# A change to a kernel

A Trainium2 kernel in raw Bass. Each change is traced through the code before it is run; then its result is given, and at the end why.

## The inputs

From the reference program:

~~~python
kernel_name = 'mk_xattn_ffn_d1_seqx_r4_2a1544'
~~~

The reference program's inputs, by name, type and shape:

~~~text
x: float32 [16, 100, 512]
ctx_2048: float32 [16, 361, 512]
L0_xattn_Wq: float32 [512, 512]
L0_xattn_bq: float32 [512]
L0_xattn_Wkv: float32 [512, 1024]
L0_xattn_bkv: float32 [1024]
L0_xattn_Wp: float32 [512, 512]
L0_xattn_bp: float32 [512]
L0_ffn_w13: float32 [2816, 512]
L0_ffn_w2: float32 [512, 1408]
L0_ffn_norm_w: float32 [1408]
~~~

## The kernel

This version passes the check below. Parts that the changes do not touch are left out, as marked.

~~~python
from contextlib import ExitStack
import numpy as np
import concourse.bass as bass
from concourse import mybir
F32, BF16, F16 = mybir.dt.float32, mybir.dt.bfloat16, mybir.dt.float16
I8, U8, U16, F32R = mybir.dt.int8, mybir.dt.uint8, mybir.dt.uint16, mybir.dt.float32r
ALU = mybir.AluOpType
ACT = mybir.ActivationFunctionType
X = mybir.AxisListType.X
P = 128
TOK, C, KEYS, H, HD = 1600, 512, 5776, 16, 32
FF = 1408
NK = C // P
NF = FF // P
NT = -(-TOK // P)
LAST = TOK - (NT - 1) * P
FULL = NT - 1
NU = -(-KEYS // P)
ULAST = KEYS - (NU - 1) * P
KP = NU * P
GH = 4
NG = H // GH
GC = GH * HD
PAIRT = 2 * FULL + 1
NA = H // 2 * PAIRT
PHASE = GH // 2 * PAIRT
PARTS = 3
WPARTS = 2
PV_PART = (0, 12, 24, 36, NU)
NPV = len(PV_PART) - 1
VT_LO = (0, 16, 32)
K_CAST, K_SPLIT, K_STORE = 1, 2, 3
LAG = 4
VRING = 4
PAD_SCORE = 1.0e30
CHUNK = 1536
CW = [min(CHUNK, KEYS - c) for c in range(0, KEYS, CHUNK)]
NC_ = len(CW)
ODD_HEAD_AT, EVEN_HEAD_AT = [1, 3, 5, 6, 8], [15, 16, 18, 20, 22]
OUT_AT = 7
NB = 4
BATCH = [list(range(b, min(b + NB, NU))) for b in range(0, NU, NB)]
NBT = len(BATCH)
WSP = 4
WP_AT = (NG - 1) * PHASE - 4
BP_AT = WP_AT + 7
EARLY_W = {0: (NG - 1) * PHASE + 8, 1: NA - PAIRT + 2, 2: NA - PAIRT + 10}
DEEP = 4
FRONT = 4
DONE_CH = (NG - 1) * GC
ROWS_AT = [(NG - 1) * PHASE + 10 + 3 * t for t in range(NT)]
W2_SPLIT = [(0, 4), (4, 8), (8, NF)]
RING = 4
MAGIC = 12582912.0
Q_AFTER = {b: [b] if b < 9 else [] for b in range(NBT)}
Q_AFTER[NBT - 1] = list(range(9, NT))
Q_HEAD = 9
LN255 = float(np.log(255.0))
EPS = 1e-5
F16_UNIT = float(2.0 ** 24)
QSCALE = float(1.0 / np.sqrt(np.float32(HD)))
def plan_units():
    steps, start = {}, 0
    for g in range(1, NG):
        for u in range(NU):
            steps[g, u] = start + u if g > 1 else -1 if u < NB else u - NB - (u - NB) // 7
        start = steps[g, NU - 1] + 7
    return steps
STEP_OF_UNIT = plan_units()
UNITS = {}
for _unit, _step in STEP_OF_UNIT.items():
    UNITS.setdefault(_step, []).append(_unit)
def tile_of(i):
    p, j = divmod(i, PAIRT)
    if j == 2 * FULL:
        return p, [(2 * p, FULL * P, LAST, 0), (2 * p + 1, FULL * P, LAST, LAST)]
    return p, [(2 * p + j // FULL, (j % FULL) * P, P, 0)]
class Chain:
    def __init__(self, eng, sem):
        self.eng, self.sem, self.n = eng, sem, 0
    def mark(self, ins):
        self.n += 1
        ins.then_inc(self.sem, 1)
    def sync(self):
        self.eng.wait_ge(self.sem, self.n)
    def link(self, ins):
        self.mark(ins)
        self.sync()
def build(nc, x, ctxt, ctxl, Wq, bq, Wkv, bkv, Wp, bp, w13T, w2T, norm_w, eye, Qd, Kd, Od, Rd, out):
    ctx = ExitStack()
    with ctx:
        def sb(name, shape, dt):
            return ctx.enter_context(nc.sbuf_tensor(name, shape, dt))
        def sem(name):
            return ctx.enter_context(nc.semaphore(name))
        ident = sb("ident", [P, P], F32)
        ones = sb("ones", [P, P], BF16)
        BK3 = sb("BK3", [P, C], BF16)
        BV = sb("BV", [P, NG], F32)
        SV = sb("SV", [P, NG], F32)
        VMX = sb("VMX", [P, 2, NBT], F32)
        VS3 = sb("VS3", [P, 2, 3], F32)
        SQN = sb("SQN", [P, NT, H], F32)
        SQP = sb("SQP", [P, H // 2], F32)
        ZB = sb("ZB", [P, NA], F32)
        RZ = sb("RZ", [P, NA], F32)
        MN = sb("MN", [P, 2, NC_], F32)
        MS = sb("MS", [P, 2, 1], F32)
        MJ = sb("MJ", [P, NC_], F32)
# ... lines 110 to 116 left out
        def tmp(name, shape, dt, scope=stage):
            return scope.enter_context(nc.sbuf_tensor(name, [P] + shape, dt))[:]
        def ring(name, n, shape, dt, scope=stage):
            return [tmp(f"{name}{r}", shape, dt, scope) for r in range(n)]
        CT = ring("CT", RING, [NK, P], F32)
        KB = ring("KB", 2, [NB, GH, HD + 1], F32)
        VV = ring("VV", 2, [NB * P], F32)
        KI = tmp("KI", [NB, GC], I8)
        KD = tmp("KD", [NB, GC], F32)
        KE = tmp("KE", [NB, GC], F32)
        KS = tmp("KS", [NB, GH, P], BF16)
        VV += [tmp(f"VV{b}", [NB * P], F32) for b in range(2, 5)]
        VB = ring("VB", VRING, [NB * P], BF16)
        WG = tmp("WG", [NK, 2, GC], F32)
        VI = [tmp("VI0", [NU, GC], BF16)]
        KT, QT = [None, None], [None, None]
        for r in (1, 0):
            KT[r], QT[r] = tmp(f"KT{r}", [KEYS], BF16), tmp(f"QT{r}", [NT * P], BF16)
        with ExitStack() as early:
            BK = tmp("BK", [C], F32, early)
            BR = tmp("BR", [C], F32, early)
            BH = tmp("BH", [C], BF16, early)
            BM = tmp("BM", [C], BF16, early)
            BL = tmp("BL", [C], BF16, early)
            BQ = tmp("BQ", [C], F32, early)
        S = ring("S", 2, [KP], F32)
        Pr = ring("Pr", 2, [NU // 2, P, 2], U8)
        PP = ring("PP", 2, [NU // 2, P], U16)
        with ExitStack() as early:
            VF = tmp("VF", [KP], F32, early)
        PT = ring("PT", 2, [NU, P], U16)
        VI.append(tmp("VI1", [NU, GC], BF16))
        with ExitStack() as early:
            WQ = tmp("WQ", [NK, C], F32, early)
            XT = ring("XT", 2, [C], F32, early)
            XN = ring("XN", 2, [C], F32, early)
            XNT = ring("XNT", 2, [NK, P], F32, early)
            QF = tmp("QF", [H, HD], F32, early)
            QS = ring("QS", 2, [H, P], BF16, early)
# ... lines 156 to 158 left out
            VV += [tmp(f"VV{b}", [len(BATCH[b]) * P - (P - ULAST) * (b == NBT - 1)], F32, early) for b in range(5, NBT)]
        with ExitStack() as early:
            OL = ring("OL", 2, [DONE_CH], F32, early)
            XR = ring("XR", 2, [C], F32, early)
            XO = ring("XO", 2, [C], F32, early)
            OT = tmp("OT", [NK - 1, P], F32, early)
        BP, BPT = XO[0], XO[1].bitcast(BF16)[:, 0:C]
        BP3 = BK3[:, :]
        XIF = [tmp("XIF0", [NK, P], F32R)]
        XI = [tmp("XI0", [C], BF16)]
        XB = ring("XB", 2, [C], F32)
        Y = tmp("Y", [C], F32)
        X1 = [tmp("X10", [C], F32)]
        XIT = tmp("XIT", [NK, P], BF16)
        OT3 = tmp("OT3", [P], F32)
        tmp("PADA", [16], F32)
        AO = tmp("AO", [NT, 2, 2 * HD], F32)
# ... lines 176 to 178 left out
        WP = tmp("WP", [NK, C], F32, stage)
# ... lines 180 to 184 left out
        IQF = ring("IQF", 2, [NF, P], F32R, stage)
        WN = tmp("WN", [FF], F32, stage)
        G = tmp("G", [FF], F32, stage)
        GW = tmp("GW", [FF], F32, stage)
        IQ = tmp("IQ", [FF], BF16, stage)
        IQT = tmp("IQT", [NF, P], BF16, stage)
        YO = ring("YO", 2, [C], F32, stage)
# ... lines 192 to 194 left out
        TG = tmp("TG", [FF], F32, stage)
        XIF.append(tmp("XIF1", [NK, P], F32R, stage))
        def halves(k):
            low = 0 if k == 2 else 1
            return W13[:, k, 1 - low, :], W13[:, k, low, :], W13F[:, k, low, :]
        PS = [ctx.enter_context(nc.psum_tensor(f"PS{i}", [P, CHUNK], F32)) for i in range(2)]
        PO = ctx.enter_context(nc.psum_tensor("PO", [P, C], F32))
        PK = ctx.enter_context(nc.psum_tensor("PK", [P, C], F32))
# ... lines 203 to 208 left out
        M = {n: sem(n) for n in names}
# ... lines 210 to 217 left out
        def unit_rows(u):
            return ULAST if u == NU - 1 else P
        def unit_bank(g, u):
            if g == 0 or STEP_OF_UNIT[g, u] < 0:
                return (PO if u % 2 else PK)[:, 0:2 * GC]
            half = g * NU + u - first_of_step(g, u)
            return PK[:, half * 2 * GC:(half + 1) * 2 * GC]
        def rows(t):
            return LAST if t == FULL else P
        def first_of_step(g, u):
            a, b = UNITS[STEP_OF_UNIT[g, u]][0]
            return a * NU + b
        def last_of_step(g, u):
            a, b = UNITS[STEP_OF_UNIT[g, u]][-1]
            return a * NU + b
# ... lines 233 to 242 left out
        def _(sp):
            def load_unit(g, u):
                k = g * NU + u
                n = unit_rows(u)
                if k >= RING:
                    sp.wait_ge(M["s_ku"], k - RING + 1)
                sp.dma_start(CT[k % RING][:, :, 0:n], ctxl if u == NU - 1 else ctxt[u]).then_inc(s_ct[k % RING], 16)
            def store_k(g, b):
                kb, us = g * NBT + b, BATCH[b]
                full = len(us) - (us[-1] == NU - 1)
                sp.wait_ge(M["s_kp"], kb + 1)
                sp.wait_ge(M["s_kh"], kb + 1)
                sp.dma_start(Kd[g, us[0] * P:(us[0] + full) * P].rearrange("(n p) h c -> p n (h c)", p=P),
                             KS[:, 0:full].rearrange("p n h c -> p n (h c)")).then_inc(M["s_kd"], 16)
                if full < len(us):
                    sp.dma_start(Kd[g, KEYS - ULAST:KEYS], KS[0:ULAST, full]).then_inc(M["s_kl"], 16)
            def load_wg(g):
                if g:
                    sp.wait_ge(M["s_ku"], g * NU)
                sp.dma_start(WG[:, :, 0, :], wkv_v[:, :, g * GC:(g + 1) * GC]).then_inc(M["s_wg"], 16)
                sp.dma_start(WG[:, :, 1, :], wkv_v[:, :, C + g * GC:C + (g + 1) * GC]).then_inc(M["s_wg1"], 16)
            def turn_v(g, b):
                kb, us = g * NBT + b, BATCH[b]
                sp.wait_ge(M["s_vg"], kb - NBT + 1)
                if b == 0 and g >= 2:
                    sp.wait_ge(M["s_pv"], PHASE * (g - 1))
                sp.dma_start_transpose(VI[g % 2][:, us[0]:us[-1] + 1, :],
                                       VB[kb % VRING][:, 0:len(us) * P]).then_inc(s_vb[kb % VRING], 16)
            def load_x(t):
                s = M[f"s_x{t % 2}"]
                if t >= 2:
                    sp.wait_ge(M["s_xn"], t - 1)
                if t < FULL:
                    sp.dma_start(XT[t % 2], x_v[t * P:(t + 1) * P, :]).then_inc(s, 16)
                else:
                    for part in range(2):
                        sp.dma_start(XT[t % 2][part * LAST:(part + 1) * LAST, :],
                                     x_v[t * P:TOK, :]).then_inc(s, 16)
# ... lines 281 to 296 left out
            def store_q(t):
                sp.wait_ge(M["s_qs"], t + 1)
                sp.dma_start(Qd[t * P:(t + 1) * P], QS[t % 2]).then_inc(M[f"s_qd{t % 2}"], 16)
            load_wg(0)
            load_unit(0, 0)
            sp.dma_start(BK, bkv[0:C].partition_broadcast(P)).then_inc(M["s_bk"], 16)
            sp.dma_start(ident[:, :], eye).then_inc(M["s_bk"], 16)
            load_x(0)
            for u in range(1, RING):
                load_unit(0, u)
            load_x(1)
            sp.dma_start(WQ, Wq.rearrange("(k p) c -> p k c", p=P)).then_inc(M["s_w"], 16)
            sp.dma_start(BQ, bq.partition_broadcast(P)).then_inc(M["s_w"], 16)
            for g in range(NG):
                sp.dma_start(BV[:, g:g + 1], bkv[C + g * GC:C + (g + 1) * GC].rearrange("(p a) -> p a", a=1)).then_inc(M["s_bv"], 16)
            load_x(2)
            nxt = RING
            for b in range(NBT):
                if b >= 3:
                    store_k(0, b - 3)
                while nxt < min(NU, NB * b + 7):
                    load_unit(0, nxt)
                    nxt += 1
# ... lines 320 to 343 left out
            def store_out(p):
                sp.wait_ge(M["s_nrm"], p + 1)
                sp.dma_start(Od[:, 2 * HD * p:2 * HD * (p + 1)].rearrange("(t p) c -> p t c", p=P),
                             AO[:, :, p % 2, :]).then_inc(M[f"s_ao{p % 2}"], 16)
            def load_rows(t):
                if t == 0:
                    sp.wait_ge(M["s_ao0"], 16 * (H // 4 - 1))
                    sp.wait_ge(M["s_ao1"], 16 * (H // 4 - 1))
                if t >= 2:
                    sp.wait_ge(M["r_tp"], t - 1)
                sp.dma_start(OL[t % 2], Od[t * P:(t + 1) * P, 0:DONE_CH]).then_inc(M[f"r_ol{t % 2}"], 16)
            def load_x_rows(t):
                if t >= 2:
                    sp.wait_ge(M["r_pr"], t - 1)
                sp.dma_start(XR[t % 2][0:rows(t), :], x_v[t * P:t * P + rows(t), :]).then_inc(M[f"r_x{t % 2}"], 16)
            def store_rows(t):
                sp.wait_ge(M["r_xo"], t + 1)
                sp.dma_start(Rd[t * P:t * P + rows(t), :], XO[t % 2][0:rows(t), :]).then_inc(M[f"r_st{t % 2}"], 16)
            def load_base(t):
                sp.wait_ge(M[f"r_st{t % 2}"], 16 * (t // 2 + 1))
                sp.wait_ge(*((M["f_x1"], t - 1) if t >= 2 else (M["r_pr"], NT - 1 + (t == 0))))
                sp.dma_start(XB[t % 2][0:rows(t), :], Rd[t * P:t * P + rows(t), :]).then_inc(M[f"f_xb{t % 2}"], 16)
            def load_w13(k, e):
                cols = slice(e * 2 * FF // WSP, (e + 1) * 2 * FF // WSP)
                sp.dma_start(halves(k)[2][:, cols], w13T[k * P:(k + 1) * P, cols]).then_inc(M[f"f_w{k % 2}"], 16)
            for n, lo in enumerate(VT_LO):
                sp.wait_ge(M["s_vt"], n + 1)
# ... lines 371 to 379 left out
            for i in range(NA):
# ... lines 381 to 392 left out
                    load_x_rows(ROWS_AT.index(i + 1))
                if i - 2 in ROWS_AT:
                    store_rows(ROWS_AT.index(i - 2))
                if 0 <= i - WP_AT < NK:
                    k = i - WP_AT
                    sp.dma_start(WP[:, k, :], Wp[k * P:(k + 1) * P, :]).then_inc(M["f_c"], 16)
                if i == BP_AT:
                    sp.wait_ge(M["s_vg"], (NG - 1) * NBT)
                    sp.dma_start(BP, bp.partition_broadcast(P)).then_inc(M["r_b"], 16)
                for k, first in EARLY_W.items():
                    if 0 <= i - first < WSP:
                        load_w13(k, i - first)
                if j in ODD_HEAD_AT:
                    load_head(2 * p + 1, ODD_HEAD_AT.index(j))
                if j in EVEN_HEAD_AT and p + 1 < H // 2:
# ... lines 408 to 417 left out
                if i == NA - 2:
                    k = NK - 1
                    sp.dma_start(halves(k)[2], w13T[k * P:(k + 1) * P, :]).then_inc(M["f_w1"], 16)
            for s in range(NT + 3):
                if s < NT:
# ... lines 423 to 429 left out
                if s == 0:
# ... lines 431 to 435 left out
                    sp.wait_ge(M["s_un"], NPV * NA)
                    sp.dma_start(WN, norm_w.partition_broadcast(P)).then_inc(M["f_wn"], 16)
                if 0 <= s - 1 < NT:
                    t = s - 1
# ... lines 440 to 452 left out
        def _(pe):
            def unit(g, u, slices=range(NK)):
# ... lines 455 to 465 left out
                for c in slices:
# ... lines 467 to 469 left out
                        else:
                            last = pe.matmul(bank[:, GC:GC + n], WG[:, d, 1, :], CT[k % RING][:, d, 0:n],
                                             start=(d == 0), stop=(d == NK - 1))
                    if c == 1:
                        if k == 0:
                            pe.wait_ge(M["s_b3"], 1)
                        pe.matmul(bank[0:n, 0:GC], ones[:, 0:n], BK3[:, g * GC:(g + 1) * GC], start=False, stop=True)
                if NK - 1 in slices:
                    last.then_inc(M["s_ku"], 1)
            pe.wait_ge(M["cst"], 1)
            def x_transpose(t):
                pe.wait_ge(M["s_xn"], t + 1)
                if t:
                    pe.wait_ge(M["s_tpe"], t)
                for c in range(NK):
                    last = pe.transpose(PS[0][:, c * P:(c + 1) * P], XN[t % 2][:, c * P:(c + 1) * P], ident[:, :])
                last.then_inc(M["s_tp"], 1)
            def query(t):
                pe.wait_ge(M["s_tpe"], t + 1)
                if t == 0:
                    pe.wait_ge(M["s_w"], 16 * 2)
                if t:
                    pe.wait_ge(M["s_qe"], t)
                for c in range(NK):
                    last = pe.matmul(PS[1][:, 0:C], XNT[t % 2][:, c, :], WQ[:, c, :],
                                     start=(c == 0), stop=(c == NK - 1))
                last.then_inc(M["s_q"], 1)
            for b in range(NBT):
                for u in BATCH[b]:
# ... lines 499 to 508 left out
            def scores(i, c):
# ... lines 510 to 520 left out
                for f in range(0, CW[c], 512):
                    w = min(512, CW[c] - f)
                    for h, q0, r, p0 in segs:
                        last = pe.matmul(PS[n % 2][p0:p0 + r, f:f + w], QT[h % 3][0:PARTS * HD, q0:q0 + r],
                                         KT[h % 3][0:PARTS * HD, c * CHUNK + f:c * CHUNK + f + w],
                                         start=True, stop=True)
                last.then_inc(M["s_qk"], 1)
            def values(i, part):
                _, segs = tile_of(i)
                g = i // PHASE
                h = segs[0][0] % GH
                w = HD * len(segs)
                pe.wait_ge(M["s_un"], NPV * i + part + 1)
                if part == 0:
                    if i % PHASE == 0:
# ... lines 536 to 539 left out
                for u in range(*PV_PART[part:part + 2]):
                    last = pe.matmul(PO[:, 0:w], PT[i % 2][:, u, :].bitcast(F16),
                                     VI[g % 2][:, u, h * HD:h * HD + w], start=(u == 0), stop=(u == NU - 1))
                last.then_inc(M["s_pv"] if part == NPV - 1 else M["s_pvp"], 1)
            def rows_turn(t, k):
                if k == 0:
                    pe.wait_ge(M[f"r_ol{t % 2}"], 16 * (t // 2 + 1))
                    pe.wait_ge(*((M["r_xo"], t) if t else (M["s_kve"], NG * NU)))
                last = pe.transpose(PK[:, k * P:(k + 1) * P], OL[t % 2][:, k * P:(k + 1) * P], ident[:, :])
                if k == NK - 2:
                    last.then_inc(M["r_tp"], 1)
            def rows_product(t, piece):
                n, cols = rows(t), slice(piece // NK * (C // 2), (piece // NK + 1) * (C // 2))
# ... lines 553 to 560 left out
                    return
                if piece == NK - 1:
                    if t == 0:
                        pe.wait_ge(M["r_b3"], 1)
                    pe.wait_ge(M[f"r_x{t % 2}"], 16 * (t // 2 + 1))
                pe.matmul(PK[0:n, cols], ident[0:n, 0:n], XR[t % 2][0:n, cols], start=False, stop=False)
                last = pe.matmul(PK[0:n, cols], ones[:, 0:n], BP3[:, cols], start=False, stop=True)
                if piece == 2 * NK - 1:
                    last.then_inc(M["r_pr"], 1)
            def front_turn(t):
                if t == 0:
                    pe.wait_ge(M["s_nr0"], 1)
                pe.wait_ge(*((M["f_x1"], t) if t else (M["r_xo"], NT)))
                pe.transpose(PK[:, 0:P], AO[:, t].rearrange("p a c -> p (a c)"), ident[:, :]).then_inc(M["f_tp"], 1)
            for i in range(NA):
                units = UNITS.get(i, [])
# ... lines 577 to 592 left out
            def transposes(t):
                if t == 2:
                    pe.wait_ge(M["s_pve"], NA)
                if t == FRONT:
                    pe.wait_ge(M["s_nrm"], H // 2)
                pe.wait_ge(M["f_tpe"], t)
                pe.transpose(PO[:, 0:P], AO[:, t].rearrange("p a c -> p (a c)"), ident[:, :]).then_inc(M["f_tp"], 1)
            def expand(t, half):
                n = rows(t)
                XF = XIF[t % 2]
                if half == 0:
                    pe.wait_ge(M["f_xif"], t + 1)
                if t:
                    pe.wait_ge(M["f_g" if half else "f_rl"], t)
                cols = range(0, FF, 512)
                for f, c in [(f, c) for c in range(NK) for f in cols] if t == 0 else [(f, c) for f in cols for c in range(NK)]:
                    w = min(512, FF - f)
                    if t == 0 and half == 0 and f == 0:
                        pe.wait_ge(M["f_lo"], c + 1)
                    for a in range(WPARTS):
                        last = pe.matmul(PS[half][0:n, f:f + w], XF[:, c, 0:n],
                                         W13[:, c, a, half * FF + f:half * FF + f + w],
                                         start=(c == 0 and a == 0), stop=(c == NK - 1 and a == WPARTS - 1))
                last.then_inc(M["f_up" if half else "f_up0"], 1)
            def project(t):
                n = rows(t)
                pe.wait_ge(M["f_tpe"], t + 1)
                if t:
                    pe.wait_ge(M["f_x1"], t)
                if t >= 4:
                    pe.wait_ge(M["f_yo"], t - 3)
                for half in range(0, P, n):
                    last = pe.matmul(PK[0:n, :], OT3[:, half:half + n], WP[:, NK - 1, :], start=(half == 0),
                                     stop=(half + n == P))
                last.then_inc(M["f_pr"], 1)
            def last_values(i):
                for c in range(NPV):
                    values(i, c)
# ... lines 631 to 684 left out
            def k_round(g, b):
                kb, n = g * NBT + b, len(BATCH[b])
                act.wait_ge(M["s_kn"], kb + 1)
                act.activation(KI[:, 0:n, :].rearrange("p n (h d) -> p n h d", d=HD), KB[kb % 2][:, 0:n, :, 0:HD],
                               ACT.Copy, scale=127.0).then_inc(M["s_ki"], 1)
                act.wait_ge(M["s_ki"], kb + 1)
                if kb:
                    act.wait_ge(M["s_kp"], kb)
                act.activation(KE[:, 0:n, :], KI[:, 0:n, :], ACT.Copy).then_inc(M["s_kc"], 1)
            def k_high(g, b):
                kb, n = g * NBT + b, len(BATCH[b])
                if kb:
                    act.wait_ge(M["s_kd"], 16 * kb)
                if b == 0 and g:
                    act.wait_ge(M["s_kl"], 16 * g)
                for a, (full, done) in enumerate(((KD, "s_k6"), (KE, "s_k8"))):
                    act.wait_ge(M[done], kb + 1)
                    top = full[:, 0:n, :].bitcast(BF16).rearrange("p n (h d w) -> p n h d w", d=HD, w=2)[:, :, :, :, 1]
                    last = act.activation(KS[:, 0:n, :, a * HD:(a + 1) * HD], top, ACT.Copy)
                last.then_inc(M["s_kh"], 1)
            act.wait_ge(M["cst"], 1)
            def x_sqrt(t):
                act.wait_ge(M["s_sd"], t + 1)
                act.activation(sd[:, t % 2, 0:1], mv[:, t % 2, 1:2], ACT.Sqrt).then_inc(M["s_act"], 1)
            def x_transposed(t):
                act.wait_ge(M["s_tp"], t + 1)
                if t >= 2:
                    act.wait_ge(M["s_q"], t - 1)
                act.activation(XNT[t % 2].rearrange("p a b -> p (a b)"), PS[0][:, 0:C], ACT.Copy).then_inc(M["s_tpe"], 1)
            def value_ints(n):
                lo = VT_LO[n]
                hi = VT_LO[n + 1] if n + 1 < len(VT_LO) else NU
                act.wait_ge(M["s_vr"], 1)
                eight = Pr[0].rearrange("p t q b -> p (t q b)").bitcast(I8)[:, lo * P:hi * P]
                act.activation(eight, VF[:, lo * P:hi * P], ACT.Copy, scale=VS3[:, 0, 2:3]).then_inc(M["s_v8"], 1)
                act.wait_ge(M["s_v8"], n + 1)
                act.activation(VI[1][:, lo:hi, :].rearrange("p u c -> p (u c)"), eight, ACT.Copy).then_inc(M["s_vt"], 1)
# ... lines 722 to 763 left out
            def rows_turned(t):
                act.wait_ge(M["r_tp"], t + 1)
                if t:
                    act.wait_ge(M["r_pr"], t)
                act.activation(OT, PK[:, 0:DONE_CH].rearrange("p (a b) -> p a b", b=P), ACT.Copy).then_inc(M["r_ot"], 1)
            def rows_out(t):
                n = rows(t)
                act.wait_ge(M["r_pr"], t + 1)
                if t >= 2:
                    act.wait_ge(M[f"r_st{t % 2}"], 16 * (t // 2))
                act.activation(XO[t % 2][0:n, :], PK[0:n, :], ACT.Copy).then_inc(M["r_xo"], 1)
            for u in UNITS[-1] + UNITS[0]:
                unit_out(*u)
            def transposed(t):
                act.wait_ge(M["f_tp"], t + 1)
                if t:
                    act.wait_ge(M["f_pr"], t)
                act.activation(OT3, (PK if t < 2 else PO)[:, 0:P], ACT.Copy).then_inc(M["f_tpe"], 1)
            def root(t):
                n = rows(t)
                act.wait_ge(M["f_sd1"], t + 1)
                act.activation(sd[0:n, 0, 0:1], mv[0:n, 0, 1:2], ACT.Sqrt).then_inc(M["f_sd1d"], 1)
# ... lines 786 to 808 left out
            def split_w2(n):
                lo, hi = W2_SPLIT[n]
                act.wait_ge(M["f_w2"], 16)
                act.wait_ge(M["f_hi"], NK + n)
                act.activation(W2[:, lo:hi, 0, :], W2F[:, lo:hi], ACT.Copy).then_inc(M["f_hi"], 1)
# ... lines 814 to 839 left out
        def _(v):
# ... lines 841 to 859 left out
            v.scalar_tensor_tensor(BK3[:, :], BL, ident[:, 2:3], BK3[:, :], ALU.mult, ALU.add).then_inc(M["s_b3"], 1)
            def batch(g, b):
# ... lines 862 to 865 left out
                K_ = kam[:, kb % 2]
# ... lines 867 to 879 left out
            def v_step(g):
                T = VS3[:, g % 2]
                link(v.tensor_reduce(T[:, 0:1], VMX[:, g % 2, :], X, ALU.max))
                link(v.tensor_scalar(T[:, 1:2], T[:, 0:1], 1.0 / 127.0, 1e-8, ALU.mult, ALU.max))
                link(v.tensor_scalar(SV[:, g:g + 1], T[:, 1:2], F16_UNIT, None, ALU.mult))
                v.reciprocal(T[:, 2:3], T[:, 1:2]).then_inc(M["s_vr"], 1)
                v.wait_ge(M["s_vr"], g + 1)
            def layernorm(t):
                j = t % 2
                v.wait_ge(M[f"s_x{j}"], 16 * (t // 2 + 1) + (16 if t == FULL else 0))
                link(v.bn_stats(st[:, j, 0:6], XT[j]))
                link(v.bn_aggr(mv[:, j, :], st[:, j, 0:6]))
                v.tensor_scalar(mv[:, j, 1:2], mv[:, j, 1:2], EPS, None, ALU.add).then_inc(M["s_sd"], 1)
                v.wait_ge(M["s_act"], t + 1)
                link(v.reciprocal(sd[:, j, 1:2], sd[:, j, 0:1]))
                if t >= 2:
                    v.wait_ge(M["s_tp"], t - 1)
                v.tensor_scalar(XN[j], XT[j], mv[:, j, 0:1], sd[:, j, 1:2], ALU.subtract, ALU.mult).then_inc(M["s_xn"], 1)
            def finish(stages):
                for _ in stages:
                    pass
# ... lines 901 to 903 left out
            def query(t):
# ... lines 905 to 908 left out
                qf = QF.rearrange("p h d -> p (h d)")
                v.tensor_tensor(qf, PS[1][:, 0:C], BQ, ALU.add).then_inc(M["s_qe"], 1)
                v.wait_ge(M["s_qe"], t + 1)
                link(v.tensor_reduce(am[:, 0, :], QF, X, ALU.max, apply_absolute_value=True))
# ... lines 913 to 916 left out
                link(v.tensor_scalar(QF, QF, MAGIC, None, ALU.add))
                if t >= 2:
                    v.wait_ge(M[f"s_qd{j}"], 16 * (t // 2))
                v.tensor_scalar(QS[j][:, :, 0:PARTS * HD].rearrange("p h (a d) -> p h a d", a=PARTS),
                                QF.unsqueeze(2).to_broadcast([P, H, PARTS, HD]), -MAGIC, None,
                                ALU.add).then_inc(M["s_qs"], 1)
            for b in range(NBT):
                for t in Q_AFTER[b]:
                    if t + 2 < NT:
                        layernorm(t + 2)
                    if t == Q_AFTER[b][0]:
                        finish(batch(0, b))
                        if b == NBT - 1:
                            v_step(0)
# ... lines 931 to 937 left out
            for i in range(NA):
                p, segs = tile_of(i)
                h, q0 = segs[0][0], segs[0][1]
                neg_step = SQN[:, q0 // P, h:h + 1] if len(segs) == 1 else SQP[:, p:p + 1]
                if i >= 2:
                    v.wait_ge(M["s_exp"], i - 1)
                for c in range(NC_):
                    n = NC_ * i + c
                    v.wait_ge(M["s_qk"], n + 1)
                    v.tensor_scalar(S[i % 2][:, c * CHUNK:c * CHUNK + CW[c]], PS[n % 2][:, 0:CW[c]], neg_step, None,
                                    ALU.mult, ALU.min, accum_out=MN[:, i % 2, c:c + 1]).then_inc(M["s_ev"], 1)
                    if c == 0:
                        stages = [batch(g, b) for g, b in dve_batches.get(i, [])]
# ... lines 951 to 969 left out
            def low_part(k):
                high, low, full = halves(k)
                v.wait_ge(M["f_hi"], k + 1)
                v.wait_ge(M["f_lo"], k)
                v.tensor_tensor(low, full, high.bitcast(F32), ALU.subtract).then_inc(M["f_lo"], 1)
            def split_w2(n):
                lo, hi = W2_SPLIT[n]
                v.wait_ge(M["f_hi"], NK + n + 1)
                v.wait_ge(M["f_lo"], NK + n)
                v.tensor_tensor(W2[:, lo:hi, 1, :], W2F[:, lo:hi], W2[:, lo:hi, 0, :].bitcast(F32),
                                ALU.subtract).then_inc(M["f_lo"], 1)
            def add_residual(t):
                n = rows(t)
                v.wait_ge(M[f"f_xb{t % 2}"], 16 * (t // 2 + 1))
                v.wait_ge(M["f_pr"], t + 1)
                v.tensor_tensor(X1[t % DEEP][0:n, :], PK[0:n, :], XB[t % 2][0:n, :], ALU.add).then_inc(M["f_x1"], 1)
            def token_stats(t):
                n, q = rows(t), t % DEEP
                v.wait_ge(M["f_x1"], t + 1)
                link(v.bn_stats(st[0:n, 0, 0:6], X1[q][0:n, :]))
                link(v.bn_aggr(mv[0:n, 0, :], st[0:n, 0, 0:6]))
                v.tensor_scalar(mv[0:n, 0, 1:2], mv[0:n, 0, 1:2], EPS, None, ALU.add).then_inc(M["f_sd1"], 1)
            def quantise_tokens(t):
                n, q = rows(t), t % DEEP
                S_ = sc[0:n, q, :]
# ... lines 995 to 1007 left out
            def ffn_out(t):
                n = rows(t)
                v.wait_ge(M["f_dn"], t + 1)
                if t >= 2:
                    v.wait_ge(M["f_out%d" % (t % 2)], 16 * (t // 2))
                v.scalar_tensor_tensor(YO[t % 2][0:n, :], PK[0:n, :], sc[0:n, t % DEEP, 1:2], X1[t % DEEP][0:n, :],
                                       ALU.mult, ALU.add).then_inc(M["f_yo"], 1)
            def hidden(t):
                n = rows(t)
                S_ = sc[0:n, t % DEEP, :]
# ... lines 1018 to 1044 left out
            v.tensor_scalar(halves(2)[0], halves(2)[2], 1.0, None, ALU.mult).then_inc(M["f_hi"], 1)
# ... lines 1046 to 1051 left out
            v.wait_ge(M["f_xit"], 16)
            v.tensor_scalar(XIF[0], XIT, 1.0, None, ALU.mult).then_inc(M["f_xif"], 1)
            add_residual(1)
            for s in range(1, NT + 3):
# ... lines 1056 to 1065 left out
        def _(gp):
            link = Chain(gp, M["s_pool"]).link
            def k_scale(g, b):
                kb, n = g * NBT + b, len(BATCH[b])
                m = n * GH
                gp.wait_ge(M["s_kr"], kb + 1)
                KA = KB[kb % 2][:, 0:n].rearrange("p n h d -> p (n h) d")[:, :, 0:HD]
                gp.tensor_tensor(KA, KA, kam[:, kb % 2, 1, 0:m].unsqueeze(2).to_broadcast([P, m, HD]),
                                 ALU.mult).then_inc(M["s_kn"], 1)
            def k_parts(g, b):
                kb, n = g * NBT + b, len(BATCH[b])
                m = n * GH
                v3 = lambda a: a[:, 0:n, :].rearrange("p n (h d) -> p (n h) d", d=HD)
                top = lambda a: a[:, 0:n, :].bitcast(BF16).rearrange("p n (h d w) -> p (n h) d w", d=HD, w=2)[:, :, :, 1]
                gp.wait_ge(M["s_kc"], kb + 1)
                if kb:
                    gp.wait_ge(M["s_kh"], kb)
                gp.tensor_tensor(v3(KD), v3(KE), kam[:, kb % 2, 0, 0:m].unsqueeze(2).to_broadcast([P, m, HD]),
                                 ALU.mult).then_inc(M["s_k6"], 1)
                gp.wait_ge(M["s_k6"], kb + 1)
                gp.tensor_tensor(v3(KE), v3(KD), top(KD), ALU.subtract).then_inc(M["s_k8"], 1)
                gp.wait_ge(M["s_k8"], kb + 1)
                if kb:
                    gp.wait_ge(M["s_kd"], 16 * kb)
                if b == 0 and g:
                    gp.wait_ge(M["s_kl"], 16 * g)
                gp.tensor_tensor(KS[:, 0:n, :, 2 * HD:3 * HD].rearrange("p n h d -> p (n h) d"), v3(KE), top(KE),
                                 ALU.subtract).then_inc(M["s_kp"], 1)
            def v_quant(g, b):
                k = g * NBT + b
                us = BATCH[b]
                w = (len(us) - 1) * P + unit_rows(us[-1])
                q = VV[b][:, 0:w]
                if b == 0:
                    gp.wait_ge(M["s_vr"], g + 1)
                link(gp.tensor_scalar(q, q, VS3[:, g % 2, 2:3], MAGIC, ALU.mult, ALU.add))
                if k >= NBT + VRING:
                    gp.wait_ge(s_vb[k % VRING], 16 * ((k - NBT) // VRING))
                gp.tensor_scalar(VB[k % VRING][:, 0:w], q, 1.0, -MAGIC, ALU.mult, ALU.add).then_inc(M["s_vg"], 1)
            def scale_wp(k):
                gp.wait_ge(M["f_c"], 16 * NK)
                gp.wait_ge(M["s_vr"], NG)
                gp.tensor_scalar(WP[:, k, :], WP[:, k, :], SV[:, k:k + 1], 1.0, ALU.mult, ALU.mult).then_inc(M["s_wp"], 1)
            def bias_parts(part):
                if part == 0:
                    gp.wait_ge(M["r_b"], 16)
                    gp.wait_ge(M["s_ku"], NG * NU)
                    link(gp.tensor_scalar(BP3, BP, 1.0, 0.0, ALU.mult, ALU.add))
                    link(gp.tensor_tensor(BP, BP, BP3, ALU.subtract))
                elif part == 1:
                    link(gp.tensor_scalar(BP3, BP3, ident[:, 0:1], 1.0, ALU.mult, ALU.mult))
                    link(gp.tensor_scalar(BPT, BP, 1.0, 0.0, ALU.mult, ALU.add))
                elif part == 2:
                    link(gp.tensor_tensor(BP, BP, BPT, ALU.subtract))
                    link(gp.tensor_scalar(BPT, BPT, ident[:, 1:2], 1.0, ALU.mult, ALU.mult))
                elif part == 3:
                    link(gp.tensor_tensor(BP3, BP3, BPT, ALU.add))
                    link(gp.tensor_scalar(BPT, BP, ident[:, 2:3], 1.0, ALU.mult, ALU.mult))
                else:
                    gp.tensor_tensor(BP3, BP3, BPT, ALU.add).then_inc(M["r_b3"], 1)
            def normalise(p):
                a = AO[:, :, p % 2, :]
                final = p == H // 2 - 1
                gp.wait_ge(M["s_pve"], PAIRT * (p + 1))
                gp.wait_ge(M["s_rz"], p + 1 + final)
                r = RZ[:, p * PAIRT:(p + 1) * PAIRT]
                lo = FRONT if final else 0
                for m in range(2):
                    w = a[:, lo:FULL, m * HD:(m + 1) * HD]
                    link(gp.tensor_tensor(w, w, r[:, m * FULL + lo:(m + 1) * FULL].unsqueeze(2).to_broadcast([P, FULL - lo, HD]),
                                          ALU.mult))
                w = a[:, FULL, :]
                gp.tensor_tensor(w, w, r[:, 2 * FULL:2 * FULL + 1].to_broadcast([P, 2 * HD]),
                                 ALU.mult).then_inc(M["s_nrm"], 1)
            def normalise_front():
                a = AO[:, :, (H // 2 - 1) % 2, :]
                gp.wait_ge(M["s_pve"], NA - PAIRT + FULL + FRONT)
                gp.wait_ge(M["s_rz"], H // 2)
                gp.wait_ge(M["s_nrm"], H // 2 - 1)
                for m in range(2):
                    w = a[:, 0:FRONT, m * HD:(m + 1) * HD]
                    r = RZ[:, NA - PAIRT + m * FULL:NA - PAIRT + m * FULL + FRONT]
                    last = gp.tensor_tensor(w, w, r.unsqueeze(2).to_broadcast([P, FRONT, HD]), ALU.mult)
                last.then_inc(M["s_nr0"], 1)
            def unpack(i, part):
                t0, t1 = PV_PART[part] // 2, PV_PART[part + 1] // 2
                if part == 0:
                    gp.wait_ge(s_tr[i % 2], 16 * (i // 2 + 1))
                if i >= 2:
                    gp.wait_ge(*((M["s_pv"], i - 1) if part == NPV - 1 else (M["s_pvp"], (NPV - 1) * (i - 2) + part + 1)))
                gp.tensor_copy(PT[i % 2][:, 2 * t0:2 * t1, :].rearrange("p (t b) q -> p t b q", b=2),
                               PP[i % 2][:, t0:t1, :].bitcast(U8).rearrange("p t (q b) -> p t b q", b=2)).then_inc(M["s_un"], 1)
            def split_w13(k):
                high, low, full = halves(k)
                gp.wait_ge(M[f"f_w{k % 2}"], 16 * WSP * (k // 2 + 1))
                gp.tensor_scalar(high, full, 1.0, 0.0, ALU.mult, ALU.add).then_inc(M["f_hi"], 1)
                gp.wait_ge(M["f_hi"], k + 1)
                gp.tensor_tensor(low, full, high.bitcast(F32), ALU.subtract).then_inc(M["f_lo"], 1)
            gp.wait_ge(M["cst"], 1)
            for b in range(NBT + 1):
                if b < NBT:
                    k_scale(0, b)
                if b:
                    k_parts(0, b - 1)
            for a in range(VRING):
                link(gp.memset(VB[a], 0.0))
            todo = []
            for g in range(1, NG):
                end = STEP_OF_UNIT[g, NU - 1]
                for b, us in enumerate(BATCH):
                    step = STEP_OF_UNIT[g, us[-1]] + 2
                    todo += [(step + 1, k_scale, (g, b)), (step + 2, k_parts, (g, b)),
                             (end + 4.95 + b * 2 / 3, v_quant, (g, b))]
            todo += [(WP_AT + 6.15 + k, scale_wp, (k,)) for k in range(NK)]
            todo += [(WP_AT + 8.15 + part, bias_parts, (part,)) for part in range(5)]
            todo += [(i + 2.3 + 0.2 * part, unpack, (i, part)) for i in range(NA) for part in range(NPV)]
            todo += [(PAIRT * (p + 1) + LAG + 1, normalise, (p,)) for p in range(H // 2 - 1)]
            todo += [(step + WSP + 1, split_w13, (k,)) for k, step in EARLY_W.items() if k < 2]
            todo += [(NA - PAIRT + FULL + FRONT + LAG + 0.15, normalise_front, ())]
            for _, work, args in sorted(todo, key=lambda w: w[0]):
                work(*args)
            normalise(H // 2 - 1)
            for s in range(1, NT + 2):
                if s < NT:
# ... lines 1190 to 1192 left out
                    gp.wait_ge(M["f_xit"], 16 * (t + 1))
                    gp.tensor_scalar(XIF[t % 2][:, :, 0:n], XIT[:, :, 0:n], 1.0, 0.0, ALU.mult, ALU.add).then_inc(M["f_xif"], 1)
                if 0 <= s - 2 < NT:
                    t, n = s - 2, rows(s - 2)
                    if t >= 2:
                        gp.wait_ge(M["f_dn"], t - 1)
                    gp.wait_ge(M["f_iqt"], 16 * (t + 1))
                    gp.tensor_scalar(IQF[t % 2][:, :, 0:n], IQT[:, :, 0:n], 1.0, 0.0, ALU.mult, ALU.add).then_inc(M["f_iqf"], 1)
                if 0 <= s - 1 < NT:
                    t, n = s - 1, rows(s - 1)
                    gp.wait_ge(M["f_fsc"], t + 1)
                    link(gp.tensor_scalar(GW[0:n, :], GW[0:n, :], sc[0:n, t % DEEP, 12:13], MAGIC, ALU.mult, ALU.add))
                    if t:
                        gp.wait_ge(M["f_iqt"], 16 * t)
                    gp.tensor_scalar(IQ[0:n, :], GW[0:n, :], 1.0, -MAGIC, ALU.mult, ALU.add).then_inc(M["f_iq"], 1)
_INS = ["x", "ctxt", "ctxl", "Wq", "bq", "Wkv", "bkv", "Wp", "bp", "w13T", "w2T", "norm_w", "eye"]
def kernel(x, ctx_2048, L0_xattn_Wq, L0_xattn_bq, L0_xattn_Wkv, L0_xattn_bkv, L0_xattn_Wp, L0_xattn_bp,
# ... lines 1210 to 1224 left out
    args = [nc.dram_tensor(n, arrays[n].shape, F32, kind="ExternalInput").ap() for n in _INS]
    scratch = [
        nc.dram_tensor("q_rows", (NT * P, H, P), BF16, kind="Internal").ap(),
        nc.dram_tensor("k_rows", (NG, KEYS, GH, P), BF16, kind="Internal").ap(),
        nc.dram_tensor("attn_out", (NT * P, C), F32, kind="Internal").ap(),
        nc.dram_tensor("base_rows", (NT * P, C), F32, kind="Internal").ap(),
    ]
    out = nc.dram_tensor("out", (TOK, C), F32, kind="ExternalOutput").ap()
# ... lines 1233 to 1236 left out
~~~

## The check

Each version is built for the chip and then run in the instruction-level simulator with its race detector on. The run must end, and the outputs must be finite and agree with the reference within bounds. A version can fail by a data race, a semaphore race, a deadlock, NaN or inf, wrong values, a read of memory that it has not written, or a refusal by the build. The simulator fills memory that was never written with NaN and refuses most reads of bytes that still belong to an earlier tile. The race detector takes semaphore waits and drains, with what follows from them, as order. Queue order serves between TensorE's matmuls and transposes, except in the row-tile case below; on another engine it does not order a compute instruction's write after an earlier compute instruction's read, whatever the distance. It also counts as data races, when nothing orders them, two engines on one PSUM bank and 32-partition quadrant, reads included; two matmuls from different row tiles of one tiling mode into one bank and quadrant; and two Pool instructions in which different Q7 cores both read or both write the same 16 partitions, the cores being counted from each operand's start partition. A wait on an engine's compute instruction covers its earlier compute instructions. Most reads of SBUF or PSUM bytes last written under another tensor's name are refused, padding included.

## Change 1, to the kernel above

~~~diff
--- before.py
+++ after.py
@@ -43,12 +43,14 @@
 NBT = len(BATCH)
 WSP = 4
 WP_AT = (NG - 1) * PHASE - 4
-BP_AT = WP_AT + 7
 EARLY_W = {0: (NG - 1) * PHASE + 8, 1: NA - PAIRT + 2, 2: NA - PAIRT + 10}
 DEEP = 4
 FRONT = 4
 DONE_CH = (NG - 1) * GC
 ROWS_AT = [(NG - 1) * PHASE + 10 + 3 * t for t in range(NT)]
+WPIECES = 8
+BIAS_AFTER = 4
+KEY_ROWS, OUT_ROWS = slice(0, 32), slice(32, 64)
 W2_SPLIT = [(0, 4), (4, 8), (8, NF)]
 RING = 4
 MAGIC = 12582912.0
@@ -139,6 +141,9 @@
             BM = tmp("BM", [C], BF16, early)
             BL = tmp("BL", [C], BF16, early)
             BQ = tmp("BQ", [C], F32, early)
+            BP = tmp("BP", [C], F32, early)[OUT_ROWS, :]
+            BPH = tmp("BPH", [C], BF16, early)[OUT_ROWS, :]
+            BPM = tmp("BPM", [C], BF16, early)[OUT_ROWS, :]
         S = ring("S", 2, [KP], F32)
         Pr = ring("Pr", 2, [NU // 2, P, 2], U8)
         PP = ring("PP", 2, [NU // 2, P], U16)
@@ -162,8 +167,7 @@
             XR = ring("XR", 2, [C], F32, early)
             XO = ring("XO", 2, [C], F32, early)
             OT = tmp("OT", [NK - 1, P], F32, early)
-        BP, BPT = XO[0], XO[1].bitcast(BF16)[:, 0:C]
-        BP3 = BK3[:, :]
+        BP3 = BK3[OUT_ROWS, :]
         XIF = [tmp("XIF0", [NK, P], F32R)]
         XI = [tmp("XI0", [C], BF16)]
         XB = ring("XB", 2, [C], F32)
@@ -310,6 +314,7 @@
             for g in range(NG):
                 sp.dma_start(BV[:, g:g + 1], bkv[C + g * GC:C + (g + 1) * GC].rearrange("(p a) -> p a", a=1)).then_inc(M["s_bv"], 16)
             load_x(2)
+            sp.dma_start(BP, bp.partition_broadcast(OUT_ROWS.stop - OUT_ROWS.start)).then_inc(M["r_b"], 16)
             nxt = RING
             for b in range(NBT):
                 if b >= 3:
@@ -396,9 +401,6 @@
                 if 0 <= i - WP_AT < NK:
                     k = i - WP_AT
                     sp.dma_start(WP[:, k, :], Wp[k * P:(k + 1) * P, :]).then_inc(M["f_c"], 16)
-                if i == BP_AT:
-                    sp.wait_ge(M["s_vg"], (NG - 1) * NBT)
-                    sp.dma_start(BP, bp.partition_broadcast(P)).then_inc(M["r_b"], 16)
                 for k, first in EARLY_W.items():
                     if 0 <= i - first < WSP:
                         load_w13(k, i - first)
@@ -473,7 +475,7 @@
                     if c == 1:
                         if k == 0:
                             pe.wait_ge(M["s_b3"], 1)
-                        pe.matmul(bank[0:n, 0:GC], ones[:, 0:n], BK3[:, g * GC:(g + 1) * GC], start=False, stop=True)
+                        pe.matmul(bank[0:n, 0:GC], ones[KEY_ROWS, 0:n], BK3[KEY_ROWS, g * GC:(g + 1) * GC], start=False, stop=True)
                 if NK - 1 in slices:
                     last.then_inc(M["s_ku"], 1)
             pe.wait_ge(M["cst"], 1)
@@ -564,7 +566,7 @@
                         pe.wait_ge(M["r_b3"], 1)
                     pe.wait_ge(M[f"r_x{t % 2}"], 16 * (t // 2 + 1))
                 pe.matmul(PK[0:n, cols], ident[0:n, 0:n], XR[t % 2][0:n, cols], start=False, stop=False)
-                last = pe.matmul(PK[0:n, cols], ones[:, 0:n], BP3[:, cols], start=False, stop=True)
+                last = pe.matmul(PK[0:n, cols], ones[OUT_ROWS, 0:n], BP3[:, cols], start=False, stop=True)
                 if piece == 2 * NK - 1:
                     last.then_inc(M["r_pr"], 1)
             def front_turn(t):
@@ -920,7 +922,19 @@
                 v.tensor_scalar(QS[j][:, :, 0:PARTS * HD].rearrange("p h (a d) -> p h a d", a=PARTS),
                                 QF.unsqueeze(2).to_broadcast([P, H, PARTS, HD]), -MAGIC, None,
                                 ALU.add).then_inc(M["s_qs"], 1)
+            def bias_parts():
+                one, two, three = [ident[OUT_ROWS, OUT_ROWS.start + a:OUT_ROWS.start + a + 1] for a in range(3)]
+                v.wait_ge(M["r_b"], 16)
+                link(v.tensor_scalar(BPH, BP, 1.0, None, ALU.mult))
+                link(v.tensor_tensor(BP, BP, BPH, ALU.subtract))
+                link(v.tensor_scalar(BPM, BP, 1.0, None, ALU.mult))
+                link(v.tensor_tensor(BP, BP, BPM, ALU.subtract))
+                link(v.tensor_scalar(BP3, BPH, one, None, ALU.mult))
+                link(v.scalar_tensor_tensor(BP3, BPM, two, BP3, ALU.mult, ALU.add))
+                v.scalar_tensor_tensor(BP3, BP, three, BP3, ALU.mult, ALU.add).then_inc(M["r_b3"], 1)
             for b in range(NBT):
+                if b == BIAS_AFTER:
+                    bias_parts()
                 for t in Q_AFTER[b]:
                     if t + 2 < NT:
                         layernorm(t + 2)
@@ -1106,23 +1120,6 @@
                 gp.wait_ge(M["f_c"], 16 * NK)
                 gp.wait_ge(M["s_vr"], NG)
                 gp.tensor_scalar(WP[:, k, :], WP[:, k, :], SV[:, k:k + 1], 1.0, ALU.mult, ALU.mult).then_inc(M["s_wp"], 1)
-            def bias_parts(part):
-                if part == 0:
-                    gp.wait_ge(M["r_b"], 16)
-                    gp.wait_ge(M["s_ku"], NG * NU)
-                    link(gp.tensor_scalar(BP3, BP, 1.0, 0.0, ALU.mult, ALU.add))
-                    link(gp.tensor_tensor(BP, BP, BP3, ALU.subtract))
-                elif part == 1:
-                    link(gp.tensor_scalar(BP3, BP3, ident[:, 0:1], 1.0, ALU.mult, ALU.mult))
-                    link(gp.tensor_scalar(BPT, BP, 1.0, 0.0, ALU.mult, ALU.add))
-                elif part == 2:
-                    link(gp.tensor_tensor(BP, BP, BPT, ALU.subtract))
-                    link(gp.tensor_scalar(BPT, BPT, ident[:, 1:2], 1.0, ALU.mult, ALU.mult))
-                elif part == 3:
-                    link(gp.tensor_tensor(BP3, BP3, BPT, ALU.add))
-                    link(gp.tensor_scalar(BPT, BP, ident[:, 2:3], 1.0, ALU.mult, ALU.mult))
-                else:
-                    gp.tensor_tensor(BP3, BP3, BPT, ALU.add).then_inc(M["r_b3"], 1)
             def normalise(p):
                 a = AO[:, :, p % 2, :]
                 final = p == H // 2 - 1
@@ -1155,12 +1152,17 @@
                     gp.wait_ge(*((M["s_pv"], i - 1) if part == NPV - 1 else (M["s_pvp"], (NPV - 1) * (i - 2) + part + 1)))
                 gp.tensor_copy(PT[i % 2][:, 2 * t0:2 * t1, :].rearrange("p (t b) q -> p t b q", b=2),
                                PP[i % 2][:, t0:t1, :].bitcast(U8).rearrange("p t (q b) -> p t b q", b=2)).then_inc(M["s_un"], 1)
-            def split_w13(k):
-                high, low, full = halves(k)
+            def split_w13(k, e):
+                cols = slice(e * 2 * FF // WPIECES, (e + 1) * 2 * FF // WPIECES)
+                high, low, full = [half[:, cols] for half in halves(k)]
                 gp.wait_ge(M[f"f_w{k % 2}"], 16 * WSP * (k // 2 + 1))
-                gp.tensor_scalar(high, full, 1.0, 0.0, ALU.mult, ALU.add).then_inc(M["f_hi"], 1)
-                gp.wait_ge(M["f_hi"], k + 1)
-                gp.tensor_tensor(low, full, high.bitcast(F32), ALU.subtract).then_inc(M["f_lo"], 1)
+                if e < WPIECES - 1:
+                    link(gp.tensor_scalar(high, full, 1.0, 0.0, ALU.mult, ALU.add))
+                    link(gp.tensor_tensor(low, full, high.bitcast(F32), ALU.subtract))
+                else:
+                    gp.tensor_scalar(high, full, 1.0, 0.0, ALU.mult, ALU.add).then_inc(M["f_hi"], 1)
+                    gp.wait_ge(M["f_hi"], k + 1)
+                    gp.tensor_tensor(low, full, high.bitcast(F32), ALU.subtract).then_inc(M["f_lo"], 1)
             gp.wait_ge(M["cst"], 1)
             for b in range(NBT + 1):
                 if b < NBT:
@@ -1177,10 +1179,10 @@
                     todo += [(step + 1, k_scale, (g, b)), (step + 2, k_parts, (g, b)),
                              (end + 4.95 + b * 2 / 3, v_quant, (g, b))]
             todo += [(WP_AT + 6.15 + k, scale_wp, (k,)) for k in range(NK)]
-            todo += [(WP_AT + 8.15 + part, bias_parts, (part,)) for part in range(5)]
             todo += [(i + 2.3 + 0.2 * part, unpack, (i, part)) for i in range(NA) for part in range(NPV)]
             todo += [(PAIRT * (p + 1) + LAG + 1, normalise, (p,)) for p in range(H // 2 - 1)]
-            todo += [(step + WSP + 1, split_w13, (k,)) for k, step in EARLY_W.items() if k < 2]
+            todo += [(step + WSP + 1 + e, split_w13, (k, e)) for k, step in EARLY_W.items() if k < 2
+                     for e in range(WPIECES)]
             todo += [(NA - PAIRT + FULL + FRONT + LAG + 0.15, normalise_front, ())]
             for _, work, args in sorted(todo, key=lambda w: w[0]):
                 work(*args)
~~~

### Trace

1. Hunks in order.
 - Constants: `BP_AT` goes; `WPIECES = 8`, `BIAS_AFTER = 4`, `KEY_ROWS` 0:32 and `OUT_ROWS` 32:64 arrive.
 - SBUF: `BP`, `BPH`, `BPM` join the early scope of `BK`..`BQ`, sliced to partitions 32..63.
 - `BP, BPT` no longer alias `XO`; `BP3 = BK3[OUT_ROWS, :]`.
 - SP: the `bp` load moves to just after `load_x(2)`, 32 partitions, `r_b`. The block at step 153 with `s_vg >= (NG-1)*NBT` goes.
 - PE: both bias matmuls contract over 32 rows, at rows 0 and 32.
 - DVE: a new `bias_parts`, called at b == 4.
 - Pool: `bias_parts` goes, with its waits on `r_b` and `s_ku`. `split_w13` becomes eight column pieces per k.

2. Constants. NT = 13, LAST = 64, FULL = 12, PAIRT = 25, PHASE = 50, NA = 200, NU = 46, ULAST = 16, NBT = 12. WP_AT = 146, old BP_AT = 153, ROWS_AT = 160, 163, ..., 196. From `plan_units`, group 1 ends at step 36, group 2 at 88, group 3 at 140.

3. Space and bytes of the new buffers. The early scope was 2048*2 + 1024*3 + 2048 = 9216 bytes and becomes 13312. It closes and `S` begins at the same place; one `S` slot is 5888*4 = 23552 bytes, so the three buffers lie under `S[0]` and the peak does not move. Could `S[0]` be written while they are still read? Its first write over the three buffers' bytes is DVE's at i = 0. The last statement of `bias_parts` increments `r_b3` and is not linked, and queue order on DVE does not order a later write after its read. However `v_step(0)` is full of `link` waits, run at b = 11 after b = 4, and a wait on a later DVE instruction covers the earlier one. Closed.

4. First reads under each name. `BP` is written by DMA under its own name and read after `v.wait_ge(M["r_b"], 16)`. `BPH` and `BPM` are written by `tensor_scalar` before they are read, each step linked. `BP` is rewritten in place between links. All three views use the tensors' own names.

5. Does the moved load wait in a circle? SP passes `load_x(2)` when `s_xn >= 1`, which is the layernorm of tile 0; DVE does not reach b = 4 before its earlier work, and SP needs nothing from b = 4 before issuing the load. No cycle.

6. Values of `BP3`. `one` is `ident[32:64, 32:33]`: 1 at partition 32 only; `two` selects 33 and `three` 34. Row 32 becomes the high bf16 part, row 33 the middle, row 34 the rest, rows 35..63 zero. `ones[OUT_ROWS, 0:n]` times these sums the three parts. For keys, the visible last statement uses `ident[:, 2:3]`, so that part is in row 2 and the identity columns put the key parts in the low rows; rows 0:32 hold the sum. Rows 32:63 of the old contents were zero and are replaced.

7. Is overwriting rows 32:63 racing PE's reads of `BK3`? Key matmuls now read `BK3[KEY_ROWS, ...]`, disjoint partitions. The initial full-height write with `s_b3` precedes `bias_parts` on DVE, and the first link inside it covers that write before the first write of `BP3`. PE reads `BP3` after `pe.wait_ge(M["r_b3"], 1)`. `s_ku` is therefore not needed for this buffer.

8. Operand rules on DVE. Every input of the new statements, pointer scalars included, starts at partition 32, one quadrant; the Trainium skill's page on the Vector engine ties held and hanging pairs to differing start quadrants. All are SBUF, element aligned, and the fp32 `ident` scalars are ordinary `[P, 1]` operands.

9. PE row tiles. The key bias has K = 32 at row 0, the output bias K = 32 at row 32; stationary and moving operands share their start partitions, both legal positions. Could the two meet in one bank? Both use `PK`. The last key unit is at step 140; the first `rows_turn` waits `s_kve >= NG * NU` = 184, ACT's evacuation of every unit, so the row-0 matmuls are complete before any row-32 matmul. Inside one accumulation the partners are K = 128, or K = 64 in the last tile (`ident[0:64, 0:64]`): other tiling modes, not two row tiles of one mode. The Trainium skill's PSUM page reports the collision for row tiles of one mode. Most of `rows_product` and `unit` is left out, but the changed lines are printed.

10. The removed SP wait, `s_vg >= 36`. What else leaned on it? Candidates are `OL`, `XR`, `XO`, which may reuse old `VV` bytes, and the W13 loads from step 158. `load_rows(0)` waits `s_ao0` and `s_ao1` at 48 each, so `store_out(5)` has landed, so `s_nrm >= 6`. On Pool `normalise(5)` sorts at 155, after the last `v_quant` at 144.95 + 22/3 = 152.28. Hence all 36 quantisations precede `OL`. `load_x_rows(0)` falls at i = 159; its neighbouring calls are left out, yet the pair-5 store belongs around 155.

11. W13 loads at 158: `turn_v(3, 11)` waits `s_vg >= 47 - 12 + 1` = 36 on SP itself. Values of tile 150 need that turn, and PE's scores run about four tiles ahead of values, so SP must issue it before the steps around 158 can progress. The order survives through that chain.

12. The removed Pool wait, `s_ku >= 184`. Pool's `k_scale(3, 11)` waits `s_kr`, and `v_quant(3, 0)` waits `s_vr >= 4`; both follow the last unit's products. No piece at 163 or later can precede the units.

13. `split_w13`. Pieces span 2816/8 = 352 columns: 0:352, ..., 2464:2816, a full cover. Key k = 0 runs at 163..170, k = 1 at 182..189. Pieces 0..6 link both instructions; piece 7 increments `f_hi`, waits `k + 1`, increments `f_lo` once. So `f_hi` and `f_lo` gain one each per k, as the later thresholds expect, and the links put pieces 0..6 before them. The pieces are column disjoint, so in-place subtraction stays elementwise.

14. Does the later finish open a semaphore race? DVE's `f_hi` increment for k = 2 comes after its 200-tile loop. That needs scores of tile 199, hence values near 195, hence `unpack(195)` at 197.3 on Pool, after 189. Likewise `f_w0` for k = 2 is loaded from SP step 185 and `f_w1` for k = 3 at 198, each beyond Pool's repeated waits for 64 at 170 and 189, since SP's progress needs those later unpacks.

15. `XO` loses its alias, so `rows_out` is its first writer under its own name, gated by `r_pr`.

16. Weighing. No certain fault emerges. The riskiest access is the write of `BK3[32:64]` while keys are still being projected; the line `BK3[KEY_ROWS, g * GC:(g + 1) * GC]` closes it. The remaining doubt is the lost `s_vg` wait, which the store and turn chains replace. The forecast is a pass.

Verdict before the run: it passes the check (chance of passing: 85 in 100).

### Result

The version passed the check. It also gave the right result on a Trainium2 chip.

## Why change 1 passed

A near version failed with a data race:

~~~text
RaceCondition: Serialization hazard (Pool instruction with Q7 core 2 reading SBUF partitions 32-47 then Pool instruction with Q7 core 0 reading SBUF partitions 32-47): the earlier instruction is Pool instruction #18 and engine Pool is only synchronized with Pool instructions through #17 when the current instruction issues; two Q7 cores both reading, or both writing, the same 16 SBUF partitions at the same time can corrupt data and hang the Pool engine (seen on trn2 hardware). Make the Pool engine wait for the earlier instruction's completion before it issues the current one.
Earlier instruction:
[cut]
~~~

From that version to this one (the hunks that bear on the fault; 3 others are left out):

~~~diff
--- before.py
+++ after.py
@@ -921,5 +923,17 @@
                                 QF.unsqueeze(2).to_broadcast([P, H, PARTS, HD]), -MAGIC, None,
                                 ALU.add).then_inc(M["s_qs"], 1)
+            def bias_parts():
+                one, two, three = [ident[OUT_ROWS, OUT_ROWS.start + a:OUT_ROWS.start + a + 1] for a in range(3)]
+                v.wait_ge(M["r_b"], 16)
+                link(v.tensor_scalar(BPH, BP, 1.0, None, ALU.mult))
+                link(v.tensor_tensor(BP, BP, BPH, ALU.subtract))
+                link(v.tensor_scalar(BPM, BP, 1.0, None, ALU.mult))
+                link(v.tensor_tensor(BP, BP, BPM, ALU.subtract))
+                link(v.tensor_scalar(BP3, BPH, one, None, ALU.mult))
+                link(v.scalar_tensor_tensor(BP3, BPM, two, BP3, ALU.mult, ALU.add))
+                v.scalar_tensor_tensor(BP3, BP, three, BP3, ALU.mult, ALU.add).then_inc(M["r_b3"], 1)
             for b in range(NBT):
+                if b == BIAS_AFTER:
+                    bias_parts()
                 for t in Q_AFTER[b]:
                     if t + 2 < NT:
@@ -1109,22 +1121,4 @@
                 gp.wait_ge(M["s_vr"], NG)
                 gp.tensor_scalar(WP[:, k, :], WP[:, k, :], SV[:, k:k + 1], 1.0, ALU.mult, ALU.mult).then_inc(M["s_wp"], 1)
-            def bias_parts(part):
-                one, two, three = [ident[OUT_ROWS, OUT_ROWS.start + a:OUT_ROWS.start + a + 1] for a in range(3)]
-                if part == 0:
-                    gp.wait_ge(M["r_b"], 16)
-                    gp.wait_ge(M["s_b3"], 1)
-                    link(gp.tensor_scalar(BP3, BP, 1.0, 0.0, ALU.mult, ALU.add))
-                    link(gp.tensor_tensor(BP, BP, BP3, ALU.subtract))
-                elif part == 1:
-                    link(gp.tensor_scalar(BP3, BP3, one, 1.0, ALU.mult, ALU.mult))
-                    link(gp.tensor_scalar(BPT, BP, 1.0, 0.0, ALU.mult, ALU.add))
-                elif part == 2:
-                    link(gp.tensor_tensor(BP, BP, BPT, ALU.subtract))
-                    link(gp.tensor_scalar(BPT, BPT, two, 1.0, ALU.mult, ALU.mult))
-                elif part == 3:
-                    link(gp.tensor_tensor(BP3, BP3, BPT, ALU.add))
-                    link(gp.tensor_scalar(BPT, BP, three, 1.0, ALU.mult, ALU.mult))
-                else:
-                    gp.tensor_tensor(BP3, BP3, BPT, ALU.add).then_inc(M["r_b3"], 1)
             def normalise(p):
                 a = AO[:, :, p % 2, :]
@@ -1176,6 +1170,4 @@
                 if b:
                     k_parts(0, b - 1)
-                if 0 <= b - 3 < 5:
-                    bias_parts(b - 3)
             for a in range(VRING):
                 link(gp.memset(VB[a], 0.0))
~~~

The riskiest place is the engine that runs `bias_parts` on operands cut by `OUT_ROWS`, which start at partition 32. A Pool instruction counts its Q7 cores from the operand's start partition (the rule the message applies). Core 0 therefore serves partitions 32-47 of such an operand, while core 2 serves them in a start-0 instruction such as those in `k_parts`.

The near version ran `bias_parts` on `gp`, called as `bias_parts(b - 3)` right after `k_parts(0, b - 1)`. The message reports core 2 and then core 0 reading 32-47, with Pool synchronised only through #17 when the earlier #18 was still open. As printed, it does not show the two instructions. Likely the earlier one is the last `tensor_tensor` of `k_parts`, which increments `s_kp` and is followed by no Pool wait on it.

Here the seven statements are `v.` instructions, such as `link(v.tensor_scalar(BPH, BP, 1.0, None, ALU.mult))`, so this work no longer runs on Pool with operands that start at partition 32. The printed Pool statements that remain take start-0 operands.

Moving the writes early is also safe for `BK3`: the key matmul reads only `BK3[KEY_ROWS, ...]`, and the row product waits for `r_b3`.

The trace in hindsight. The forecast was right. Step 8 came nearest to the deciding place: it checked the start partitions of the new operands, but for DVE quadrants only. Steps 7 and 9 closed the sharing of `BK3` and the two row tiles. The trace never asked what a partition-32 start means for Pool's cores, which is what broke the near version. Steps 10, 11 and 14 leaned on left-out SP and PE lines ("belongs around 155", "about four tiles ahead"). The pass settles for the checker that dropping the `s_vg` wait opens no race in this version.

To carry over. When work is cut to a slice that starts at a non-zero partition, check which engine runs it: on Pool the Q7 cores shift with the start, so an unwaited neighbour starting at 0 can share 16 partitions with a different core.
